# A change to a kernel

A Trainium2 kernel in raw Bass. Each change is traced through the code before it is run; then its result is given, and at the end why.

## The inputs

From the reference program:

~~~python
kernel_name = 'mk_adj_preln_d2_adj_r2_2fbaab'
_drawn_inputs = setup_inputs
def setup_inputs(seed: int=0):
    np.random.seed(seed)
    _w = jnp.asarray
    def _rec_inputs():
        import jax
        import jax.numpy as jnp
        _gk = jax.random.key(seed)
        x = -0.0005207 + 1.001 * jax.random.normal(jax.random.fold_in(_gk, 1), (4096, 128), jnp.float32)
        _a = jax.random.bernoulli(jax.random.fold_in(_gk, 2), 0.00390625, (4096, 4096))
        _a = jnp.logical_or(_a, jnp.swapaxes(_a, -1, -2))
        _a = jnp.logical_or(_a, jnp.eye(4096, dtype=bool))
        _af = _a.astype(jnp.float32)
        _af = _af * jax.random.uniform(jax.random.fold_in(_gk, 3), (4096, 4096), jnp.float32, 0.05, 5.41998)
        adj = _af
        return (x, adj)
    x, adj = _rec_inputs()
    def _L0_gnn_setup():
        import jax, jax.numpy as jnp
        import numpy as np
        N = 4096
        C = 128
        key = jax.random.key(seed)
        k1, k2, k3 = jax.random.split(key, 3)
        x = jax.random.normal(k1, (N, C), dtype=jnp.float32)
        evals = jax.random.uniform(k2, (N,), dtype=jnp.float32)
        evecs = jax.random.normal(k3, (N, N), dtype=jnp.float32)
        t = jnp.ones((1,), dtype=jnp.float32)
        return {'x': x, 'evals': evals, 'evecs': evecs, 't': t}
    _L0_gnn_all = _L0_gnn_setup()
    _L0_gnn_in = {k: v for k, v in _L0_gnn_all.items() if k in ('evals', 't')}
    del _L0_gnn_all
    def _L1_gnn_setup():
        import jax, jax.numpy as jnp
        import numpy as np
        N = 4096
        D = 128
        CUTOFF = 1.0
        MU = 1.0
        SIGMA = 0.5
        def sensitivity(r, mu, sigma):
            return jnp.exp(-(1.0 / r - 1.0 / mu) ** 2 / (2.0 * sigma * sigma))
        key = jax.random.key(seed)
        k_z, k_d, k_w = jax.random.split(key, 3)
        z = jax.random.normal(k_z, (N, D), dtype=jnp.float32)
        dist_matrix = jax.random.uniform(k_d, (N, N), dtype=jnp.float32) * 2.0 + 0.05
        W = jax.random.normal(k_w, (D, D), dtype=jnp.float32)
        B = jnp.zeros((D,), dtype=jnp.float32)
        return {'z': z, 'dist_matrix': dist_matrix, 'W': W, 'B': B}
    _L1_gnn_all = _L1_gnn_setup()
    _L1_gnn_in = {k: v for k, v in _L1_gnn_all.items() if k in ('W', 'B')}
    del _L1_gnn_all
    return {'x': x, 'adj': adj, 'L0_gnn_evals': _L0_gnn_in['evals'], 'L0_gnn_t': _L0_gnn_in['t'], 'L1_gnn_W': _L1_gnn_in['W'], 'L1_gnn_B': _L1_gnn_in['B']}
def setup_inputs(seed=0):
    import zlib
    import numpy as np
    out = dict(_drawn_inputs(seed))
    spreads = {'L1_gnn_B': (0.0, 0.8)}
    factors = {'L1_gnn_W': 8.0}
    for name, (base, spread) in spreads.items():
        noise = np.random.default_rng([zlib.crc32(name.encode()), seed]).standard_normal(out[name].shape)
        drawn = base * np.exp(spread * noise) if base else spread * noise
        out[name] = jnp.asarray(drawn.astype(out[name].dtype))
    for name, factor in factors.items():
        out[name] = (out[name] * factor).astype(out[name].dtype)
    return out
~~~

## The kernel

This version passes the check below. Parts that the changes do not touch are left out, as marked.

~~~python
import concourse.bass as bass
from concourse import mybir
from contextlib import ExitStack
def adjacency_diffusion_message_kernel(nc: bass.Bass, x_in: bass.AP, adj: bass.AP, evals: bass.AP, t_in: bass.AP,
                                       w_in: bass.AP, b_in: bass.AP, out: bass.AP):
    fp32 = mybir.dt.float32
    ALU = mybir.AluOpType
    ACT = mybir.ActivationFunctionType
    P = 128
    N, C = x_in.shape
    BLOCKS = 4
    ROWS = BLOCKS * P
    TILES = 8
    COLS = TILES * P
    CHUNKS = N // ROWS
    STRIPS = N // COLS
    UNITS = CHUNKS * STRIPS
# ... lines 18 to 28 stand in the diff
    EPS = 1e-5
# ... lines 30 to 38 stand in the diff
    ctx = ExitStack()
    with ctx:
        def sb(name, shape):
            return ctx.enter_context(nc.sbuf_tensor(name, shape, fp32))
        def sem(name):
# ... lines 44 to 64 stand in the diff
        ev_rows = sb("ev_rows", [N // P, P])
        t_sb = sb("t_sb", [P, 1])
        t_neg = sb("t_neg", [P, 1])
        coef = sb("coef", [P, N // P])
# ... lines 69 to 76 left out
        ps = ctx.enter_context(nc.psum_tensor("ps", [P, 8, 512], fp32))
        x_here = [sem(f"x_here{c}") for c in range(CHUNKS)]
        small_here = sem("small_here")
        ident_ready = sem("ident_ready")
        eps_ready = sem("eps_ready")
        t_ready = sem("t_ready")
        ev_transposed = sem("ev_transposed")
# ... lines 84 to 92 stand in the diff
        sq_done = sem("sq_done")
        exp_done = sem("exp_done")
        weight_done = sem("weight_done")
        w_stored = [sem(f"w_stored{i}") for i in range(RING)]
        w_here = [sem(f"w_here{i}") for i in range(RING)]
        spec_copied = sem("spec_copied")
        spec_turned = sem("spec_turned")
        s_ready = sem("s_ready")
        diffuse_done = sem("diffuse_done")
        message_done = sem("message_done")
        acc_copied = sem("acc_copied")
# ... lines 104 to 116 left out
        h2t_ready = sem("h2t_ready")
        msg_summed = sem("msg_summed")
        msg_ready = sem("msg_ready")
        out_ready = sem("out_ready")
        out_stored = sem("out_stored")
        def bodies(eng, phase, period, periods=BODY):
# ... lines 123 to 128 left out
        def count(phase, b, j):
            return phase * UNITS + BODY * b + j
        def late(phase, first, j, lag):
            return phase - 1 if first and j < lag else phase
        def tails(phase, b, first, j):
# ... lines 134 to 138 left out
            return [f for f in found if f[0] in (DIFFUSE, MESSAGE) and f[2] >= 1]
        def ended_strip(phase, b, first):
            if phase == SPECTRUM and not first:
                return b - 1
# ... lines 143 to 161 stand in the diff
            def period(phase, b, first, j):
                g = count(phase, b, j)
                u = BODY * b + j
                slot = j % RING
                if phase != DRAIN:
# ... lines 167 to 193 stand in the diff
                    v = BODY * bb + jj
                    sp.wait_ge(x_here[0], 16)
                    sp.wait_ge(w_stored[jj % RING], 16 * (LOADS + BODY // RING * bb + jj // RING + 1))
                    if phase == MESSAGE and first and j == 4:
                        for i in range(RING):
                            sp.wait_ge(w_stored[i], 16 * LOADS)
                    if late(phase, first, j, 4 + RING) == MESSAGE:
                        sp.wait_ge(message_done, v - RING + 1)
                    sp.dma_start(w_back[:, jj % RING],
                                 w_dram[2 * bb + jj // STRIPS, jj % STRIPS]).then_inc(w_here[jj % RING], 16)
            sp.dma_start(x[:, 0], x_chunks[0]).then_inc(x_here[0], 16)
            sp.dma_start(unit_full[:, 0], adj_full[0, 0]).then_inc(unit_here[0], 16)
            sp.dma_start(x[:, 1], x_chunks[1]).then_inc(x_here[1], 16)
            for j in range(1, BODY):
                period(SPECTRUM, 0, True, j)
                if j + 1 < CHUNKS:
                    sp.dma_start(x[:, j + 1], x_chunks[j + 1]).then_inc(x_here[j + 1], 16)
            with sp.Fori(1, BODIES) as b:
                for j in range(BODY):
                    period(SPECTRUM, b, False, j)
            bodies(sp, DIFFUSE, period)
            bodies(sp, MESSAGE, period)
# ... lines 216 to 225 stand in the diff
            pool.wait_ge(ident_ready, 1)
            nc.gpsimd.affine_select(out=ident[:, :], in_=ident[:, :], compare_op=ALU.not_equal, fill=1.0, base=0,
# ... lines 228 to 295 stand in the diff
                if not isinstance(n, int) or n >= 2:
                    act.wait_ge(rstd_done, n - 1)
                nc.scalar.activation(ln_var[:, par], mv[:, par, :, 1], ACT.Ln,
                                     bias=eps_sb[:, :]).then_inc(lnvar_done, 1)
                act.wait_ge(lnvar_done, n + 1)
                nc.scalar.activation(rstd0[:, par], ln_var[:, par], ACT.Exp, scale=-0.5).then_inc(rstd0_done, 1)
            def period(phase, b, first, j):
# ... lines 303 to 309 stand in the diff
                        par = parity(j, step)
                        if ph == DIFFUSE:
                            act.wait_ge(diffuse_done, GROUPS * STRIPS * (chunk + 1))
                        else:
                            act.wait_ge(message_done, STRIPS * (chunk + 1))
# ... lines 315 to 347 stand in the diff
            act.wait_ge(ev_transposed, 1)
            act.wait_ge(t_ready, 1)
            nc.scalar.activation(coef[:, :], ps[:, 2, 0:N // P], ACT.Exp, scale=t_neg[:, :]).then_inc(coef_ready, 1)
            rstd_start(1, 1)
            bodies(act, SPECTRUM, period)
            bodies(act, DIFFUSE, period)
            bodies(act, MESSAGE, period)
            bodies(act, DRAIN, period, 7)
# ... lines 356 to 386 stand in the diff
                for i in range(BLOCKS):
                    last = nc.vector.bn_stats(bn[:, par, i], rows[:, i])
                last.then_inc(bn_done, 1)
                dve.wait_ge(bn_done, n + 1)
                nc.vector.memset(newton[:, par, 0:1], 0.0)
                for i in range(BLOCKS):
                    last = nc.vector.bn_aggr(mv[:, par, i], bn[:, par, i])
                last.then_inc(mv_done, 1)
            def ln_apply(n, par, rows, centred):
                dve.wait_ge(rstd0_done, n + 1)
                nc.vector.tensor_tensor(newton[:, par], rstd0[:, par], rstd0[:, par], ALU.mult).then_inc(nr1_done, 1)
                dve.wait_ge(nr1_done, n + 1)
                nc.vector.scalar_tensor_tensor(out=newton[:, par], in0=mv[:, par, :, 1], scalar=EPS,
                                               in1=newton[:, par], op0=ALU.add, op1=ALU.mult).then_inc(nr2_done, 1)
# ... lines 401 to 404 left out
                nc.vector.tensor_tensor(rstd[:, par], newton[:, par], rstd0[:, par], ALU.mult).then_inc(rstd_done, 1)
                dve.wait_ge(rstd_done, n + 1)
                for i in range(BLOCKS):
                    last = nc.vector.tensor_scalar(centred[:, i], rows[:, i], mv[:, par, i, 0:1],
                                                   rstd[:, par, i:i + 1], ALU.subtract, ALU.mult)
                last.then_inc(centred_done, 1)
# ... lines 411 to 417 left out
            def period(phase, b, first, j):
                strip = ended_strip(phase, b, first)
                if strip is not None and j == 2:
                    dve.wait_ge(spec_turned, strip + 1)
                    dve.wait_ge(coef_ready, 1)
                    nc.vector.tensor_tensor(
                        s[:, bass.ds(strip * TILES, TILES), :],
                        ps[:, 2:4, :].rearrange("p a (t c) -> p (a t) c", c=C),
                        coef[:, bass.ds(strip * TILES, TILES)].unsqueeze(2).broadcast_to([P, TILES, C]),
# ... lines 427 to 434 stand in the diff
                        dve.wait_ge(x1_ready, chunk + 1)
                        ln_stats(CHUNKS + chunk, par, x[:, chunk])
# ... lines 437 to 451 stand in the diff
                if phase == SPECTRUM and first and j + 2 < CHUNKS:
                    ln_x_stats(j + 2)
# ... lines 454 to 460 stand in the diff
            bodies(dve, MESSAGE, period)
# ... lines 462 to 486 stand in the diff
                elif j == 0:
                    pe.wait_ge(spec_copied, b)
                for i in range(BLOCKS):
                    for half in range(2):
                        last = nc.tensor.matmul(ps[:, half, :], h[:, j, i, :],
                                                unit_full[:, j % RING, i, half * 512:(half + 1) * 512],
                                                start=(j == 0 and i == 0), stop=(j == BODY - 1 and i == BLOCKS - 1))
                last.then_inc(spectrum_used, 1)
                strip_tail(phase, b, first, j)
            def strip_tail(phase, b, first, j):
                strip = ended_strip(phase, b, first)
                if strip is None or j != 1:
                    return
                pe.wait_ge(spec_copied, strip + 1)
# ... lines 501 to 526 stand in the diff
                    pe.wait_ge(acc_copied, 2 * b + acc - 1)
                for t in range(2):
                    tile = 2 * q + t
                    last = nc.tensor.matmul(ps[:, acc, :], s[:, strip * TILES + tile, :], adj_t[:, j % 2, tile, :],
# ... lines 531 to 543 stand in the diff
                for i in range(BLOCKS):
                    last = nc.tensor.transpose(ps[:, bank, i * P:(i + 1) * P], acc_t[:, i * P:(i + 1) * P],
                                               ident[:, :])
                last.then_inc(acc_turned, 1)
# ... lines 548 to 554 stand in the diff
                        turn_acc(ph, chunk, bank)
                    if (ph, step) == (DIFFUSE, 3):
                        pe.wait_ge(centred_done, CHUNKS + chunk + 1)
# ... lines 558 to 578 stand in the diff
            def message_sum(phase, b, first, j):
                ph = late(phase, first, j, MSG_LAG)
                if ph != MESSAGE:
                    return
                g = count(phase, b, j) - MSG_LAG
                jj = (j - MSG_LAG) % BODY
                bb = b if j >= MSG_LAG else (BODIES - 1 if first else b - 1)
                strip, acc, slot = jj % STRIPS, jj // STRIPS, jj % RING
                if strip == 0:
# ... lines 588 to 619 stand in the diff
            bodies(pe, DIFFUSE, diffuse_period)
            bodies(pe, MESSAGE, message_period)
            bodies(pe, DRAIN, drain_period, 7)
_INS = ["x", "adj", "L0_gnn_evals", "L0_gnn_t", "L1_gnn_W", "L1_gnn_B"]
def kernel(**inputs):
# ... lines 625 to 634 left out
    rows, cols = arrays["in_x_dram"].shape
# ... lines 636 to 639 left out
~~~

## The check

Each version is built for the chip and then run in the instruction-level simulator with its race detector on. The run must end, and the outputs must be finite and agree with the reference within bounds. A version can fail by a data race, a semaphore race, a deadlock, NaN or inf, wrong values, a read of memory that it has not written, or a refusal by the build. The simulator fills memory that was never written with NaN and refuses most reads of bytes that still belong to an earlier tile.

## Change 1, to the kernel above

~~~diff
--- before.py
+++ after.py
@@ -18,11 +18,13 @@
     BODY = 8
     BODIES = UNITS // BODY
     SPECTRUM, DIFFUSE, MESSAGE, DRAIN = range(4)
-    N_W = {SPECTRUM: 2, DIFFUSE: 3, MESSAGE: 3}
-    FIRST_W = {SPECTRUM: 0, DIFFUSE: 2, MESSAGE: 5}
+    N_W = {SPECTRUM: 2, DIFFUSE: 2, MESSAGE: 4}
+    FIRST_W = {SPECTRUM: 0, DIFFUSE: 2, MESSAGE: 4}
     STORED = FIRST_W[MESSAGE]
-    W_MAX = max(N_W.values())
-    GROUPS = 4
+    GROUPS = TILES // 2
+    QUADS = 4
+    B32 = 32
+    R_BLOCKS = ROWS // B32
     RING = 4
     LOADS = UNITS // RING
     MSG_LAG = 4
@@ -30,9 +32,11 @@
     T_MIN = 1e-8
     R_TINY = float(2.0 ** -30)
     SIGN_OFF = 0x7FFFFFFF
-    assert N_W[SPECTRUM] == 2 and FIRST_W[DIFFUSE] == N_W[SPECTRUM]
+    assert N_W[SPECTRUM] == N_W[DIFFUSE] == FIRST_W[DIFFUSE] == 2 and TILES * B32 * QUADS == COLS
     assert STORED == N_W[SPECTRUM] + N_W[DIFFUSE] and STORED + N_W[MESSAGE] == TILES
     adj_full = adj.rearrange("(n b p) (k c) -> n k p b c", b=BLOCKS, p=P, c=COLS)
+    adj_quads = adj.rearrange("(n r i) (k q c) -> n k q i r c", r=R_BLOCKS, i=B32, q=QUADS, c=COLS // QUADS)
+    ev_quads = evals.rearrange("(k q t j) -> k t q j", q=QUADS, t=TILES, j=B32)
     x_chunks = x_in.rearrange("(n b p) c -> n p b c", b=BLOCKS, p=P)
     out_chunks = out.rearrange("(n b p) c -> n p b c", b=BLOCKS, p=P)
     w_dram = nc.dram_tensor("weights_t", [CHUNKS, STRIPS, P, STORED, ROWS], fp32).ap()
@@ -44,21 +48,27 @@
             return ctx.enter_context(nc.semaphore(name))
         unit = sb("unit", [P, RING, BLOCKS * COLS])
         unit_full = unit[:, :, :].rearrange("p r (b c) -> p r b c", b=BLOCKS)
-        MSG_COLS = N_W[MESSAGE] * P
-        E_PART = BLOCKS * MSG_COLS
-        unit_msg = unit[:, :, 0:E_PART].rearrange("p r (b c) -> p r b c", b=BLOCKS)
+        unit_quads = unit[:, :, :].rearrange("p r (b c) -> p r b c", b=R_BLOCKS)
+        MSG_COLS = N_W[MESSAGE] * B32
+        E_PART = R_BLOCKS * MSG_COLS
+        unit_msg = unit[:, :, 0:E_PART].rearrange("p r (b c) -> p r b c", b=R_BLOCKS)
         w_back = unit[:, :, E_PART:E_PART + STORED * ROWS].rearrange("p r (t n) -> p r t n", t=STORED)
         x = sb("x", [P, CHUNKS, BLOCKS, C])
         h = sb("h", [P, CHUNKS, BLOCKS, C])
-        msg = h
-        s = sb("s", [P, N // P, C])
+        msg = h[:, :, :, :].rearrange("p n b c -> p (n b) c")
         adj_t = sb("adj_t", [P, 2, TILES, ROWS])
-        mag = sb("mag", [P, RING, W_MAX, ROWS])
-        weight = sb("weight", [P, RING, W_MAX, ROWS])
-        spec_t = sb("spec_t", [P, COLS])
+        work = sb("work", [P, 4, RING * 2 * ROWS])
+        s = work[:, 0, :].rearrange("p (t c) -> p t c", c=C)
+        def ring(first, n_quarters):
+            return work[:, first:first + n_quarters, :].rearrange("p a (r n) -> p (a r) n", n=ROWS * N_W[MESSAGE]
+                                                                  if n_quarters == 2 else 2 * ROWS)
+        stage = work[:, 2, 0:2 * 2 * ROWS].rearrange("p (r n) -> p r n", r=2)
+        mag = {SPECTRUM: ring(1, 1), DIFFUSE: ring(1, 1), MESSAGE: ring(0, 2)}
+        weight = {SPECTRUM: ring(3, 1), DIFFUSE: ring(3, 1), MESSAGE: ring(2, 2)}
+        spec_t = sb("spec_t", [P, TILES, P])
         acc_t = sb("acc_t", [P, ROWS])
         h2 = sb("h2", [P, BLOCKS, C])
-        h2_t = sb("h2_t", [P, ROWS])
+        h2_t = sb("h2_t", [P, TILES, P])
         ident = sb("ident", [P, P])
         w_sb = sb("w_sb", [C, C])
         b_sb = sb("b_sb", [P, C])
@@ -84,9 +94,12 @@
         coef_ready = sem("coef_ready")
         unit_here = [sem(f"unit_here{i}") for i in range(RING)]
         spectrum_used = sem("spectrum_used")
-        turned = [sem(f"turned{i}") for i in range(3)]
-        copied = [sem(f"copied{i}") for i in range(3)]
+        turned = sem("turned")
+        copied = sem("copied")
+        diffuse_turned = sem("diffuse_turned")
+        message_turned = sem("message_turned")
         mag_done = sem("mag_done")
+        abs_done = sem("abs_done")
         ln_done = sem("ln_done")
         inv_done = sem("inv_done")
         z_done = sem("z_done")
@@ -143,19 +156,18 @@
             if phase == DIFFUSE and first:
                 return STRIPS - 1
             return None
-        def copied_count(phase, u):
-            if phase == DIFFUSE:
-                return GROUPS * u + (FIRST_W[DIFFUSE] + N_W[DIFFUSE] - 1) // 2 + 1
-            return u + 1
         def w_tiles(phase):
             first_tile = FIRST_W[DIFFUSE] if phase == DIFFUSE else 0
             return slice(first_tile, first_tile + N_W[phase])
+        def from_adj(ph):
+            return adj_t[:, :, w_tiles(ph), :].rearrange("p s t n -> p s (t n)")
+        unit_tiles = unit[:, :, :].rearrange("p r (bq t j) -> p r t bq j", t=TILES, j=B32)
+        def strip_of(phase, b, first, j, step):
+            return b - 1 if not first else BODIES - 1
         def parity(j, step):
             return 1 if step == j else 0
-        def tail_bank(phase, chunk_parity, last):
-            if phase == MESSAGE:
-                return chunk_parity
-            return 1 if last else 2 + chunk_parity
+        def tail_bank(phase, chunk_parity):
+            return chunk_parity + (2 if phase == DIFFUSE else 0)
         block = ctx.enter_context(nc.Block())
         @block.sync
         def _(sp):
@@ -167,27 +179,33 @@
                     old = late(phase, first, j, RING)
                     if old == SPECTRUM:
                         sp.wait_ge(spectrum_used, g - RING + 1)
+                        sp.wait_ge(z_done, g - RING + 1)
                     elif old == DIFFUSE:
-                        sp.wait_ge(turned[DIFFUSE], GROUPS * (g - RING - UNITS) + GROUPS)
+                        sp.wait_ge(diffuse_turned, GROUPS * (g - RING - UNITS) + GROUPS)
                     elif old == MESSAGE:
-                        sp.wait_ge(turned[MESSAGE], u - RING + 1)
+                        sp.wait_ge(message_turned, u - RING + 1)
                     if phase == SPECTRUM:
-                        src, dst = adj_full[j, b], unit_full[:, slot]
-                    elif phase == DIFFUSE:
-                        src, dst = adj_full[2 * b + j // STRIPS, j % STRIPS], unit_full[:, slot]
+                        sp.dma_start(unit_full[:, slot], adj_full[j, b]).then_inc(unit_here[slot], 16)
                     else:
-                        src = adj_full[2 * b + j // STRIPS, j % STRIPS][:, :, STORED * P:COLS]
-                        dst = unit_msg[:, slot]
-                    sp.dma_start(dst, src).then_inc(unit_here[slot], 16)
-                ph = late(phase, first, j, 7)
-                if ph in (SPECTRUM, DIFFUSE):
+                        for q in range(QUADS):
+                            src = adj_quads[2 * b + j // STRIPS, j % STRIPS, q]
+                            dst = unit_quads if phase == DIFFUSE else unit_msg
+                            if phase == MESSAGE:
+                                src = src[:, :, STORED * B32:TILES * B32]
+                            sp.dma_start(dst[q * B32:(q + 1) * B32, slot], src).then_inc(unit_here[slot], 16)
+                if late(phase, first, j, BODY) == SPECTRUM:
+                    bb = BODIES - 1 if first else b - 1
+                    sp.wait_ge(copied, BODY * bb + j + 1)
+                    sp.dma_start(w_dram[j, bb][:, 0:N_W[SPECTRUM], :],
+                                 stage[:, j % 2].rearrange("p (t n) -> p t n", n=ROWS)).then_inc(w_stored[j % RING], 16)
+                if late(phase, first, j, 7) == DIFFUSE:
                     jj = (j - 7) % BODY
                     bb = b if j >= 7 else (BODIES - 1 if first else b - 1)
-                    chunk, strip = (jj, bb) if ph == SPECTRUM else (2 * bb + jj // STRIPS, jj % STRIPS)
-                    f = FIRST_W[ph]
-                    sp.wait_ge(weight_done, count(ph, bb, jj) + 1)
-                    sp.dma_start(w_dram[chunk, strip][:, f:f + N_W[ph], :],
-                                 weight[:, jj % RING, 0:N_W[ph], :]).then_inc(w_stored[jj % RING], 16)
+                    f = FIRST_W[DIFFUSE]
+                    sp.wait_ge(weight_done, count(DIFFUSE, bb, jj) + 1)
+                    sp.dma_start(w_dram[2 * bb + jj // STRIPS, jj % STRIPS][:, f:f + N_W[DIFFUSE], :],
+                                 weight[DIFFUSE][:, jj % RING].rearrange("p (t n) -> p t n", n=ROWS))\
+                        .then_inc(w_stored[jj % RING], 16)
                 if late(phase, first, j, 4) == MESSAGE:
                     jj = (j - 4) % BODY
                     bb = b if j >= 4 else (BODIES - 1 if first else b - 1)
@@ -216,10 +234,6 @@
             bodies(sp, DRAIN, period, 4)
         @block.gpsimd
         def _(pool):
-            pool.dma_start(ev_rows[:, :], evals.rearrange("(t p) -> t p", p=P)).then_inc(small_here, 16)
-            pool.dma_start(t_sb[:, :], t_in.partition_broadcast(P)).then_inc(small_here, 16)
-            pool.dma_start(w_sb[:, :], w_in).then_inc(small_here, 16)
-            pool.dma_start(b_sb[:, :], b_in.partition_broadcast(P)).then_inc(small_here, 16)
             nc.gpsimd.memset(tiny_sb[:, :], R_TINY).then_inc(eps_ready, 1)
             nc.gpsimd.memset(eps_sb[:, :], EPS).then_inc(eps_ready, 1)
             nc.gpsimd.memset(ident[:, :], 0.0).then_inc(ident_ready, 1)
@@ -228,68 +242,79 @@
                                     pattern=[[-1, P]], channel_multiplier=1).then_inc(ident_ready, 1)
         @block.scalar
         def _(act):
-            def copy_unit(phase, b, first, j, q):
-                g = count(phase, b, j)
+            def copy_unit(phase, b, first, j):
+                if late(phase, first, j, 4) != SPECTRUM:
+                    return
+                jj = (j - 4) % BODY
+                bb = b if j >= 4 else (BODIES - 1 if first else b - 1)
+                if not (phase == SPECTRUM and first and j < 6):
+                    old = (j - 6) % BODY
+                    ob = b if j >= 6 else (BODIES - 1 if first else b - 1)
+                    act.wait_ge(w_stored[old % RING], 16 * (BODY // RING * ob + old // RING + 1))
+                act.wait_ge(turned, BODY * bb + jj + 1)
+                bank, n = 4 + 2 * (jj % 2), N_W[SPECTRUM]
+                nc.scalar.activation(stage[:, jj % 2], ps[:, bank:bank + n, :].rearrange("p t n -> p (t n)"),
+                                     ACT.Copy).then_inc(copied, 1)
+            def mag_unit(phase, b, first, j):
                 u = BODY * b + j
-                if not (phase == SPECTRUM and first and j < 2):
-                    act.wait_ge(z_done, g - 1)
-                if phase == DIFFUSE:
-                    if not (first and j < 2):
-                        act.wait_ge(diffuse_done, GROUPS * (u - 2) + q + 1)
-                    act.wait_ge(turned[DIFFUSE], GROUPS * u + q + 1)
-                    bank, tile, n = 4 + 2 * (q % 2), 2 * q, 2
-                elif phase == SPECTRUM:
-                    act.wait_ge(turned[SPECTRUM], u + 1)
-                    bank, tile, n = 4 + 2 * (j % 2), 0, N_W[SPECTRUM]
-                else:
-                    if first and j < 2:
-                        act.wait_ge(diffuse_done, GROUPS * (UNITS - 2 + j) + GROUPS)
-                    act.wait_ge(turned[MESSAGE], u + 1)
-                    bank, tile, n = (2 if j % 2 else 5), 0, N_W[MESSAGE]
-                nc.scalar.activation(adj_t[:, j % 2, tile:tile + n, :], ps[:, bank:bank + n, :],
-                                     ACT.Copy).then_inc(copied[phase], 1)
+                act.wait_ge(diffuse_turned, GROUPS * u + FIRST_W[DIFFUSE] // 2 + 1)
+                act.wait_ge(weight_done, UNITS + u - RING + 1)
+                nc.scalar.activation(mag[DIFFUSE][:, j % RING], from_adj(DIFFUSE)[:, j % 2],
+                                     ACT.Abs).then_inc(abs_done, 1)
             def ln_unit(phase, b, first, j):
                 ph = late(phase, first, j, 1)
                 if ph not in (SPECTRUM, DIFFUSE, MESSAGE):
                     return
                 g = count(phase, b, j) - 1
-                slot, n = (j - 1) % RING, N_W[ph]
-                act.wait_ge(mag_done, g + 1)
+                slot = (j - 1) % RING
+                if ph == SPECTRUM:
+                    act.wait_ge(mag_done, g + 1)
+                elif ph == DIFFUSE:
+                    act.wait_ge(abs_done, g - UNITS + 1)
+                else:
+                    act.wait_ge(mag_done, g - UNITS + 1)
                 old = late(phase, first, j, 1 + RING)
-                if old in (SPECTRUM, DIFFUSE):
-                    bb = b if j >= 1 + RING else (b - 1 if not first else BODIES - 1)
-                    act.wait_ge(w_stored[slot],
-                                16 * (LOADS * old + BODY // RING * bb + ((j - 1 - RING) % BODY) // RING + 1))
+                bb = b if j >= 1 + RING else (b - 1 if not first else BODIES - 1)
+                loads = BODY // RING * bb + ((j - 1 - RING) % BODY) // RING + 1
+                if old == SPECTRUM:
+                    act.wait_ge(turned, g - RING + 1)
+                elif old == DIFFUSE and ph == DIFFUSE:
+                    act.wait_ge(w_stored[slot], 16 * (LOADS + loads))
+                elif old == DIFFUSE and j == 1:
+                    for i in (2, 3):
+                        act.wait_ge(w_stored[i], 16 * LOADS)
+                elif old == DIFFUSE and j in (3, 4):
+                    for i in (2 * (j - 3), 2 * (j - 3) + 1):
+                        act.wait_ge(w_stored[i], 16 * 2 * LOADS)
                 elif old == MESSAGE:
                     act.wait_ge(message_done, g - RING - MESSAGE * UNITS + 1)
-                nc.scalar.activation(weight[:, slot, 0:n, :], mag[:, slot, 0:n, :], ACT.Ln,
+                nc.scalar.activation(weight[ph][:, slot], mag[ph][:, slot], ACT.Ln,
                                      bias=tiny_sb[:, :]).then_inc(ln_done, 1)
             def square_unit(phase, b, first, j):
                 ph = late(phase, first, j, 2)
                 if ph not in (SPECTRUM, DIFFUSE, MESSAGE):
                     return
                 g = count(phase, b, j) - 2
-                slot, n = (j - 2) % RING, N_W[ph]
+                slot = (j - 2) % RING
                 act.wait_ge(z_done, g + 1)
-                nc.scalar.activation(weight[:, slot, 0:n, :], mag[:, slot, 0:n, :],
-                                     ACT.Square).then_inc(sq_done, 1)
+                nc.scalar.activation(weight[ph][:, slot], mag[ph][:, slot], ACT.Square).then_inc(sq_done, 1)
             def inv_unit(phase, b, first, j):
                 ph = late(phase, first, j, 1)
                 if ph not in (SPECTRUM, DIFFUSE, MESSAGE):
                     return
                 g = count(phase, b, j) - 1
-                slot, n = (j - 1) % RING, N_W[ph]
+                slot = (j - 1) % RING
                 act.wait_ge(ln_done, g + 1)
-                nc.scalar.activation(weight[:, slot, 0:n, :], weight[:, slot, 0:n, :], ACT.Exp,
+                nc.scalar.activation(weight[ph][:, slot], weight[ph][:, slot], ACT.Exp,
                                      scale=-1.0).then_inc(inv_done, 1)
             def exp_unit(phase, b, first, j):
                 ph = late(phase, first, j, 2)
                 if ph not in (SPECTRUM, DIFFUSE, MESSAGE):
                     return
                 g = count(phase, b, j) - 2
-                slot, n = (j - 2) % RING, N_W[ph]
+                slot = (j - 2) % RING
                 act.wait_ge(sq_done, g + 1)
-                nc.scalar.activation(weight[:, slot, 0:n, :], weight[:, slot, 0:n, :], ACT.Exp,
+                nc.scalar.activation(weight[ph][:, slot], weight[ph][:, slot], ACT.Exp,
                                      scale=-2.0).then_inc(exp_done, 1)
             def rstd_start(n, par):
                 act.wait_ge(mv_done, n + 1)
@@ -303,7 +328,9 @@
                 strip = ended_strip(phase, b, first)
                 if strip is not None and j == 0:
                     act.wait_ge(spectrum_used, BODY * (strip + 1))
-                    nc.scalar.activation(spec_t[:, :], ps[:, 0:2, :], ACT.Copy).then_inc(spec_copied, 1)
+                    nc.scalar.activation(spec_t[:, :, :].rearrange("p t (q j) -> p q t j", q=QUADS),
+                                         ps[:, 0:2, :].rearrange("p a (q t j) -> p (a q) t j", q=2, t=TILES),
+                                         ACT.Copy).then_inc(spec_copied, 1)
                 for ph, chunk, step in tails(phase, b, first, j):
                     n = chunk + (CHUNKS if ph == MESSAGE else 0)
                     if (ph, step) in ((DIFFUSE, 1), (MESSAGE, 4)):
@@ -315,33 +342,32 @@
                         act.wait_ge(acc_turned, n)
                         nc.scalar.activation(acc_t[:, :], ps[:, par, :], ACT.Copy).then_inc(acc_copied, 1)
                     if (ph, step) == (DIFFUSE, 4):
-                        bank = tail_bank(DIFFUSE, parity(j, step), ph != phase and parity(j, step) == 1)
+                        par = parity(j, step)
                         act.wait_ge(h2_turned, chunk + 1)
-                        nc.scalar.activation(h2_t[:, :], ps[:, bank, :], ACT.Relu).then_inc(h2t_ready, 1)
+                        nc.scalar.activation(
+                            h2_t[:, :, :].rearrange("p t (a q j) -> p a q t j", a=2, q=2)[:, par],
+                            ps[:, tail_bank(ph, par), :].rearrange("p (q t j) -> p q t j", q=2, t=TILES), ACT.Relu).then_inc(h2t_ready, 1)
                     if (ph, step) == (MESSAGE, 6):
                         act.wait_ge(out_ready, chunk + 1)
                         act.dma_start(out_chunks[chunk], x[:, chunk]).then_inc(out_stored, 16)
+                copy_unit(phase, b, first, j)
+                ln_unit(phase, b, first, j)
+                square_unit(phase, b, first, j)
+                inv_unit(phase, b, first, j)
+                exp_unit(phase, b, first, j)
                 if phase == DIFFUSE:
-                    copy_unit(phase, b, first, j, 0)
-                    ln_unit(phase, b, first, j)
-                    copy_unit(phase, b, first, j, 1)
-                    square_unit(phase, b, first, j)
-                    copy_unit(phase, b, first, j, 2)
-                    inv_unit(phase, b, first, j)
-                    copy_unit(phase, b, first, j, 3)
-                    exp_unit(phase, b, first, j)
-                else:
-                    if phase != DRAIN:
-                        copy_unit(phase, b, first, j, 0)
-                    ln_unit(phase, b, first, j)
-                    square_unit(phase, b, first, j)
-                    inv_unit(phase, b, first, j)
-                    exp_unit(phase, b, first, j)
+                    mag_unit(phase, b, first, j)
                 for ph, chunk, step in tails(phase, b, first, j):
                     if (ph, step) == (DIFFUSE, 2):
                         rstd_start(CHUNKS + chunk, parity(j, step))
                 if phase == SPECTRUM and first and j + 2 < CHUNKS:
                     rstd_start(j + 2, j % 2)
+            for k in range(STRIPS):
+                act.dma_start(ev_rows[k * TILES:(k + 1) * TILES, :].rearrange("t (q j) -> t q j", q=QUADS),
+                              ev_quads[k]).then_inc(small_here, 16)
+            act.dma_start(t_sb[:, :], t_in.partition_broadcast(P)).then_inc(small_here, 16)
+            act.dma_start(w_sb[:, :], w_in).then_inc(small_here, 16)
+            act.dma_start(b_sb[:, :], b_in.partition_broadcast(P)).then_inc(small_here, 16)
             nc.scalar.preload_act_table_set("natural_log_exp_and_others")
             act.wait_ge(eps_ready, 2)
             rstd_start(0, 0)
@@ -356,31 +382,70 @@
             act.wait_ge(out_stored, 16 * CHUNKS)
         @block.vector
         def _(dve):
+            def diffuse_turn(b, first, j, q):
+                u = BODY * b + j
+                if q == 0:
+                    dve.wait_ge(unit_here[j % RING],
+                                16 * (LOADS + QUADS * (BODY // RING * b + j // RING + 1)))
+                if not (first and j < 2):
+                    dve.wait_ge(diffuse_done, GROUPS * (u - 2) + q + 1)
+                if q * 2 == FIRST_W[DIFFUSE] and not (first and j < 2):
+                    dve.wait_ge(z_done, UNITS + u - 1)
+                src = unit_quads[:, j % RING, :, 2 * q * B32:(2 * q + 2) * B32].rearrange("p r (t i) -> p t r i", t=2)
+                dst = adj_t[:, j % 2, 2 * q:2 * q + 2, :].rearrange("p t (r i) -> p t r i", i=B32)
+                nc.vector.transpose(dst, src).then_inc(diffuse_turned, 1)
+            def message_turn(b, first, j):
+                dve.wait_ge(unit_here[j % RING],
+                            16 * (LOADS + QUADS * (LOADS + BODY // RING * b + j // RING + 1)))
+                if first and j < 2:
+                    dve.wait_ge(diffuse_done, GROUPS * (UNITS - 1 + j))
+                dve.wait_ge(z_done, 2 * UNITS + BODY * b + j - 1)
+                for q in range(N_W[MESSAGE] // 2):
+                    src = unit_msg[:, j % RING, :, 2 * q * B32:(2 * q + 2) * B32]\
+                        .rearrange("p r (t i) -> p t r i", t=2)
+                    dst = adj_t[:, j % 2, 2 * q:2 * q + 2, :].rearrange("p t (r i) -> p t r i", i=B32)
+                    last = nc.vector.transpose(dst, src)
+                last.then_inc(message_turned, 1)
             def mag_unit(phase, b, first, j):
-                if phase == DRAIN:
-                    return
-                u, n = BODY * b + j, N_W[phase]
-                dve.wait_ge(copied[phase], copied_count(phase, u))
-                nc.vector.tensor_scalar(mag[:, j % RING, 0:n, :].bitcast(mybir.dt.int32),
-                                        adj_t[:, j % 2, w_tiles(phase), :].bitcast(mybir.dt.int32),
-                                        SIGN_OFF, None, ALU.bitwise_and).then_inc(mag_done, 1)
+                u = BODY * b + j
+                dst = mag[phase][:, j % RING]
+                if not (phase == SPECTRUM and first and j < RING):
+                    dve.wait_ge(weight_done, count(phase, b, j) - RING + 1)
+                if phase == SPECTRUM:
+                    dve.wait_ge(unit_here[j % RING], 16 * (BODY // RING * b + j // RING + 1))
+                    dst = dst.rearrange("p (t bq j) -> p t bq j", t=N_W[SPECTRUM], j=B32)
+                    src = unit_tiles[:, j % RING, 0:N_W[SPECTRUM]]
+                else:
+                    dve.wait_ge(message_turned, u + 1)
+                    if first and j == 0:
+                        dve.wait_ge(diffuse_done, GROUPS * UNITS)
+                    src = from_adj(phase)[:, j % 2]
+                nc.vector.tensor_scalar(dst.bitcast(mybir.dt.int32), src.bitcast(mybir.dt.int32), SIGN_OFF, None,
+                                        ALU.bitwise_and).then_inc(mag_done, 1)
             def z_unit(phase, b, first, j):
                 ph = late(phase, first, j, 1)
                 if ph not in (SPECTRUM, DIFFUSE, MESSAGE):
                     return
-                g, slot, n = count(phase, b, j) - 1, (j - 1) % RING, N_W[ph]
+                g, slot = count(phase, b, j) - 1, (j - 1) % RING
                 dve.wait_ge(inv_done, g + 1)
-                nc.vector.scalar_tensor_tensor(out=mag[:, slot, 0:n, :], in0=adj_t[:, (j - 1) % 2, w_tiles(ph), :],
-                                               scalar=1.0, in1=weight[:, slot, 0:n, :], op0=ALU.subtract,
-                                               op1=ALU.mult).then_inc(z_done, 1)
+                if ph == SPECTRUM:
+                    rows = [(unit_tiles[:, slot, t],
+                             *(buf[ph][:, slot, t * ROWS:(t + 1) * ROWS].rearrange("p (bq j) -> p bq j", j=B32)
+                               for buf in (mag, weight))) for t in range(N_W[SPECTRUM])]
+                else:
+                    rows = [(from_adj(ph)[:, (j - 1) % 2], mag[ph][:, slot], weight[ph][:, slot])]
+                for r, z, inv in rows:
+                    last = nc.vector.scalar_tensor_tensor(out=z, in0=r, scalar=1.0, in1=inv, op0=ALU.subtract,
+                                                          op1=ALU.mult)
+                last.then_inc(z_done, 1)
             def mask_unit(phase, b, first, j):
                 ph = late(phase, first, j, 3)
                 if ph not in (SPECTRUM, DIFFUSE, MESSAGE):
                     return
-                g, slot, n = count(phase, b, j) - 3, (j - 3) % RING, N_W[ph]
+                g, slot = count(phase, b, j) - 3, (j - 3) % RING
                 dve.wait_ge(exp_done, g + 1)
-                nc.vector.scalar_tensor_tensor(out=weight[:, slot, 0:n, :], in0=mag[:, slot, 0:n, :], scalar=0.0,
-                                               in1=weight[:, slot, 0:n, :], op0=ALU.is_lt,
+                nc.vector.scalar_tensor_tensor(out=weight[ph][:, slot], in0=mag[ph][:, slot], scalar=0.0,
+                                               in1=weight[ph][:, slot], op0=ALU.is_lt,
                                                op1=ALU.mult).then_inc(weight_done, 1)
             def ln_stats(n, par, rows):
                 nc.vector.memset(newton[:, par, 1:2], 0.0)
@@ -427,8 +492,7 @@
                         ALU.mult).then_inc(s_ready, 1)
                 for ph, chunk, step in tails(phase, b, first, j):
                     par = parity(j, step)
-                    bank = ps[:, tail_bank(ph, par, ph != phase and par == 1), :]\
-                        .rearrange("p (b c) -> p b c", c=C)
+                    bank = ps[:, tail_bank(ph, par), :].rearrange("p (b c) -> p b c", c=C)
                     if (ph, step) == (DIFFUSE, 2):
                         dve.wait_ge(acc_turned, chunk + 1)
                         nc.vector.tensor_tensor(x[:, chunk], x[:, chunk], bank, ALU.add).then_inc(x1_ready, 1)
@@ -437,15 +501,29 @@
                     if (ph, step) == (DIFFUSE, 3):
                         dve.wait_ge(h2_turned, chunk)
                         ln_apply(CHUNKS + chunk, par, x[:, chunk], h2)
-                    if (ph, step) == (DIFFUSE, 5):
-                        dve.wait_ge(msg_summed, chunk + 1)
-                        nc.vector.tensor_tensor(msg[:, chunk], bank, b_sb[:, :].unsqueeze(1).broadcast_to([P, BLOCKS, C]),
+                    if (ph, step, par) == (DIFFUSE, 5, 1):
+                        k = strip_of(phase, b, first, j, step)
+                        dve.wait_ge(msg_summed, k + 1)
+                        nc.vector.tensor_tensor(msg[:, bass.ds(k * TILES, TILES), :],
+                                                ps[:, 4:6, :].rearrange("p a (t c) -> p (a t) c", c=C),
+                                                b_sb[:, :].unsqueeze(1).broadcast_to([P, TILES, C]),
                                                 ALU.add).then_inc(msg_ready, 1)
                     if (ph, step) == (MESSAGE, 5):
                         dve.wait_ge(acc_turned, CHUNKS + chunk + 1)
                         nc.vector.tensor_tensor(x[:, chunk], x[:, chunk], bank, ALU.add).then_inc(out_ready, 1)
-                mag_unit(phase, b, first, j)
+                if phase == DIFFUSE:
+                    diffuse_turn(b, first, j, 0)
+                    diffuse_turn(b, first, j, 1)
+                    z_unit(phase, b, first, j)
+                    diffuse_turn(b, first, j, 2)
+                    mask_unit(phase, b, first, j)
+                    diffuse_turn(b, first, j, 3)
+                    return
+                if phase == MESSAGE:
+                    message_turn(b, first, j)
                 mask_unit(phase, b, first, j)
+                if phase != DRAIN:
+                    mag_unit(phase, b, first, j)
                 if phase == SPECTRUM and first and j + 1 < CHUNKS:
                     ln_x_apply(j + 1)
                 z_unit(phase, b, first, j)
@@ -454,7 +532,7 @@
             ln_x_stats(0)
             ln_x_stats(1)
             ln_x_apply(0)
-            dve.wait_ge(small_here, 64)
+            dve.wait_ge(small_here, 16 * (STRIPS + 3))
             nc.vector.tensor_scalar(t_neg[:, :], t_sb[:, :], T_MIN, -1.0, ALU.max, ALU.mult).then_inc(t_ready, 1)
             bodies(dve, SPECTRUM, period)
             bodies(dve, DIFFUSE, period)
@@ -462,25 +540,22 @@
             bodies(dve, DRAIN, period, 7)
         @block.tensor
         def _(pe):
-            def unit_arrived(phase, b, j):
-                pe.wait_ge(unit_here[j % RING], 16 * (LOADS * phase + BODY // RING * b + j // RING + 1))
             def turn_unit(phase, b, first, j):
-                u = BODY * b + j
-                bank = 4 + 2 * (j % 2) if phase == SPECTRUM else (2 if j % 2 else 5)
-                src = unit_full if phase == SPECTRUM else unit_msg
-                if not (first and j < 2):
-                    pe.wait_ge(copied[phase], u - 1)
-                elif phase == MESSAGE:
-                    pe.wait_ge(copied[DIFFUSE], GROUPS * UNITS)
-                    if j == 1:
-                        pe.wait_ge(msg_ready, CHUNKS - 1)
-                for t in range(N_W[phase]):
+                if late(phase, first, j, 4) != SPECTRUM:
+                    return
+                jj = (j - 4) % BODY
+                bb = b if j >= 4 else (BODIES - 1 if first else b - 1)
+                pe.wait_ge(weight_done, BODY * bb + jj + 1)
+                if not (phase == SPECTRUM and first and j < 6):
+                    pe.wait_ge(copied, BODY * bb + jj - 1)
+                for t in range(N_W[SPECTRUM]):
                     for i in range(BLOCKS):
-                        last = nc.tensor.transpose(ps[:, bank + t, i * P:(i + 1) * P],
-                                                   src[:, j % RING, i, t * P:(t + 1) * P], ident[:, :])
-                last.then_inc(turned[phase], 1)
+                        at = t * ROWS + i * P
+                        last = nc.tensor.transpose(ps[:, 4 + 2 * (jj % 2) + t, i * P:(i + 1) * P],
+                                                   weight[SPECTRUM][:, jj % RING, at:at + P], ident[:, :])
+                last.then_inc(turned, 1)
             def spectrum_period(phase, b, first, j):
-                unit_arrived(phase, b, j)
+                pe.wait_ge(unit_here[j % RING], 16 * (BODY // RING * b + j // RING + 1))
                 turn_unit(phase, b, first, j)
                 if first:
                     pe.wait_ge(h_ready, j + 1)
@@ -501,26 +576,15 @@
                 pe.wait_ge(coef_ready, 1)
                 for t in range(TILES):
                     last = nc.tensor.transpose(ps[:, 2 + t // 4, (t % 4) * P:(t % 4 + 1) * P],
-                                               spec_t[:, t * P:(t + 1) * P], ident[:, :])
+                                               spec_t[:, t, :], ident[:, :])
                 last.then_inc(spec_turned, 1)
-            def diffuse_turn(b, first, j, q):
-                u = BODY * b + j
-                n = GROUPS * u + q
-                if first and j == 0 and q < 2:
-                    pe.wait_ge(copied[SPECTRUM], UNITS)
-                else:
-                    pe.wait_ge(copied[DIFFUSE], n - 1)
-                for t in range(2):
-                    for i in range(BLOCKS):
-                        c = (2 * q + t) * P
-                        last = nc.tensor.transpose(ps[:, 4 + 2 * (q % 2) + t, i * P:(i + 1) * P],
-                                                   unit_full[:, j % RING, i, c:c + P], ident[:, :])
-                last.then_inc(turned[DIFFUSE], 1)
             def diffuse_sum(b, first, j, q):
                 u = BODY * b + j
                 strip = j % STRIPS
                 acc = j // STRIPS
-                pe.wait_ge(copied[DIFFUSE], GROUPS * u + q + 1)
+                pe.wait_ge(diffuse_turned, GROUPS * u + q + 1)
+                if q == 0 and first and j == 0:
+                    pe.wait_ge(spec_copied, STRIPS)
                 if q == 0 and first and j < STRIPS:
                     pe.wait_ge(s_ready, strip + 1)
                 if q == 0 and strip == 0 and not first:
@@ -531,13 +595,6 @@
                                             start=(strip == 0 and tile == 0),
                                             stop=(strip == STRIPS - 1 and tile == TILES - 1))
                 last.then_inc(diffuse_done, 1)
-            def diffuse_sum_late(phase, b, first, j, q):
-                if q >= 2:
-                    diffuse_sum(b, first, j, q - 2)
-                elif j > 0:
-                    diffuse_sum(b, first, j - 1, q + 2)
-                elif not first:
-                    diffuse_sum(b - 1, False, BODY - 1, q + 2)
             def turn_acc(ph, chunk, bank):
                 n = chunk + (CHUNKS if ph == MESSAGE else 0)
                 pe.wait_ge(acc_copied, n + 1)
@@ -548,7 +605,7 @@
             def chunk_tails(phase, b, first, j):
                 for ph, chunk, step in tails(phase, b, first, j):
                     par = parity(j, step)
-                    bank = tail_bank(ph, par, ph != phase and par == 1)
+                    bank = tail_bank(ph, par)
                     if (ph, step) == (DIFFUSE, 1):
                         if first and ph == phase:
                             pe.wait_ge(s_ready, STRIPS)
@@ -558,21 +615,22 @@
                         for i in range(BLOCKS):
                             last = nc.tensor.transpose(ps[:, bank, i * P:(i + 1) * P], h2[:, i], ident[:, :])
                         last.then_inc(h2_turned, 1)
-                    if (ph, step) == (DIFFUSE, 4):
+                    if (ph, step, par) == (DIFFUSE, 4, 1):
+                        k = strip_of(phase, b, first, j, step)
                         pe.wait_ge(h2t_ready, chunk + 1)
-                        for i in range(BLOCKS):
-                            last = nc.tensor.matmul(ps[:, bank, i * P:(i + 1) * P], h2_t[:, i * P:(i + 1) * P],
+                        if ph == phase and first:
+                            pe.wait_ge(copied, UNITS)
+                        for t in range(TILES):
+                            last = nc.tensor.matmul(ps[:, 4 + t // 4, (t % 4) * P:(t % 4 + 1) * P],
+                                                    h2_t[:, t, :],
                                                     w_sb[:, :], start=True, stop=True)
                         last.then_inc(msg_summed, 1)
                     if (ph, step) == (MESSAGE, 4):
                         turn_acc(ph, chunk, bank)
             def diffuse_period(phase, b, first, j):
-                unit_arrived(phase, b, j)
+                turn_unit(phase, b, first, j)
                 for q in range(GROUPS):
-                    diffuse_turn(b, first, j, q)
-                    if first and j == 0 and q == 2:
-                        pe.wait_ge(spec_copied, STRIPS)
-                    diffuse_sum_late(phase, b, first, j, q)
+                    diffuse_sum(b, first, j, q)
                     if q == 1:
                         strip_tail(phase, b, first, j)
                         chunk_tails(phase, b, first, j)
@@ -588,32 +646,27 @@
                     if first and phase == MESSAGE:
                         pe.wait_ge(acc_copied, CHUNKS - 1)
                     else:
-                        pe.wait_ge(msg_ready, CHUNKS)
+                        pe.wait_ge(acc_copied, CHUNKS)
                 if first and phase == MESSAGE:
-                    pe.wait_ge(msg_ready, 2 * strip + 2)
+                    pe.wait_ge(msg_ready, strip + 1)
                 pe.wait_ge(w_here[slot], 16 * (BODY // RING * bb + jj // RING + 1))
                 for t in range(STORED):
-                    nc.tensor.matmul(ps[:, acc, :], msg[:, 2 * strip + t // 4, t % 4, :], w_back[:, slot, t, :],
+                    nc.tensor.matmul(ps[:, acc, :], msg[:, strip * TILES + t, :], w_back[:, slot, t, :],
                                      start=(strip == 0 and t == 0), stop=False)
                 pe.wait_ge(weight_done, g + 1)
                 for t in range(STORED, TILES):
-                    last = nc.tensor.matmul(ps[:, acc, :], msg[:, 2 * strip + t // 4, t % 4, :],
-                                            weight[:, slot, t - STORED, :],
+                    last = nc.tensor.matmul(ps[:, acc, :], msg[:, strip * TILES + t, :],
+                                            weight[MESSAGE][:, slot, (t - STORED) * ROWS:(t - STORED + 1) * ROWS],
                                             start=False, stop=(strip == STRIPS - 1 and t == TILES - 1))
                 last.then_inc(message_done, 1)
             def message_period(phase, b, first, j):
-                if first and j == 0:
-                    diffuse_sum(BODIES - 1, False, BODY - 1, 2)
-                    diffuse_sum(BODIES - 1, False, BODY - 1, 3)
-                unit_arrived(phase, b, j)
-                turn_unit(phase, b, first, j)
                 message_sum(phase, b, first, j)
                 chunk_tails(phase, b, first, j)
             def drain_period(phase, b, first, j):
                 message_sum(phase, b, first, j)
                 chunk_tails(phase, b, first, j)
             pe.wait_ge(ident_ready, 2)
-            pe.wait_ge(small_here, 64)
+            pe.wait_ge(small_here, 16 * (STRIPS + 3))
             nc.tensor.transpose(ps[:, 2, 0:N // P], ev_rows[:, :], ident[0:N // P, 0:N // P])\
                 .then_inc(ev_transposed, 1)
             bodies(pe, SPECTRUM, spectrum_period)
~~~

### Trace

1. The hunks, in order.
 - Constants: `N_W` 2/2/4, `FIRST_W` 0/2/4, so `STORED` = 4. New: `QUADS`, `B32`, `R_BLOCKS` = 16, `adj_quads`, `ev_quads`.
 - SBUF: `work` (4 quarters of 4096 fp32) holds `s`, `stage`, `mag`, `weight`; `msg` aliases `h`; `spec_t` and `h2_t` change shape.
 - Semaphores: single `turned`/`copied`; `diffuse_turned`, `message_turned`, `abs_done`. `tail_bank` gives 2/3 for DIFFUSE and 0/1 for MESSAGE.
 - SP: four loads per DIFFUSE or MESSAGE unit; the SPECTRUM store comes from `stage`, 8 periods late.
 - Pool loses its DMAs, ACT gains them, and `small_here` totals 7·16.
 - ACT: `copy_unit` at lag 4, Abs for DIFFUSE, new waits in `ln_unit`, permuted copies.
 - DVE: 32×32 transposes, mag and z from `unit` in SPECTRUM, message add by strip.
 - PE: transposes weights instead of adj; no half-unit lag; message matmuls go to banks 4,5.

2. Space. unit 64 KiB, x 16, h 16, adj_t 32, work 64, spec_t 4, acc_t 2, h2 2, h2_t 4 make 204 KiB. ident, w_sb, b_sb and ev_rows add 2, giving 210944 B. coef, t_sb and t_neg add 136 B. The omitted lines hold small statistics tiles. About 212992 B are usable, so roughly 1.9 KB remains. The declarations themselves are not printed.

3. Do the permutations agree? The load puts adj[n·512+r·32+i, k·1024+q·256+c] at partition q·32+i. The block transpose yields dst[q·32+j, t, r·32+i], which is column q·256+t·32+j, row r·32+i. `spec_t` view `p t (q j) -> p q t j` reads columns (a q) t j, the same map. `ev_quads` is (k q t j), the same. `h2_t` with a=par gives (a q) over the 1024 rows of two chunks, the same. In SPECTRUM, `unit_tiles` bq = b·4+q, so a 128-wide piece at t·512+b·128 is (q j) of row block b; after the PE transpose the row is b·128+p. All four agree.

4. Load counts. SPECTRUM gives 8·16 per slot and DIFFUSE 64 per unit. The DIFFUSE wait at b=0, j=0 is 16·(8+4) = 192, the full sum; MESSAGE starts at 16·(8+32+4). A slot's next load waits for `diffuse_turned` or `message_turned`, whose producer passed the full count. SPECTRUM's loads wait on both readers, `spectrum_used` and `z_done`.

5. Stage ring. `copy_unit` in period g handles unit g-4 and waits for the store of g-6, which SP issues in period g+2. Is there a cycle? SP's load g+2 needs unit g-2's `spectrum_used` and `z_done`; z(g-2) is in DVE period g-1 and inv in ACT period g-1. Neither needs ACT period g. At the boundary, ACT D0 wants unit 26, stored at SP D2 (`z_done` 31). ACT D1 wants unit 27, SP D3, `z_done` 32, which is DVE D0 after ACT D0's inv. ACT D3 wants unit 29, SP D5, `diffuse_turned` 8, which is DVE D1. No cycle.

6. Weight slots. In SPECTRUM, ln(g) waits for `turned` g-3, so unit g-4 is transposed. In DIFFUSE it waits for the store of unit g-4, issued at SP period g+3; that load needs turn g-1. At MESSAGE j=0 the formula gives 16·(8+6+0+1), unit 27 of slot 3: right.

7. Quarter aliasing at MESSAGE. mag slots 0,1 lie over `s`: `diffuse_done` 128 is waited at j=0. Slot 2 lies over D slots 0,1: at j=2 `weight_done` 63 covers units 60,61. Slot 3 at j=3 waits 64. Weight slot 0 lies over `stage`: ln at j=1 waits `w_stored[2]` and `[3]` ≥ 128, the stores of units 30 and 31. Slot 1 lies on unused bytes. Slots 2 and 3 lie over D weights: ln at j=3 and j=4 waits for 256 on slots 0,1 and then 2,3. D unit 31 is stored at SP M6, whose load needs `message_turned` 3 (DVE M2) and `weight_done` 64 (DVE M2). Its earlier `w_back` transfers need only stored units. ACT M4 is not upstream.

8. adj_t. `diffuse_turn` waits for `diffuse_done` 4(u-2)+q+1 and, for q=1, `z_done` 32+u-1. z follows abs and ln, so ACT's read is over as well. Abs waits for `diffuse_turned` 4u+2, which contains tiles 2,3. MESSAGE waits for `diffuse_done` 124 and 128 at j=0,1 and for `z_done` 64+u-1. At j=1 that is 64, made by DVE's own M0.

9. Banks 4,5. The first message matmul is at DIFFUSE b=1, j=4, par 1. The guard `if ph == phase and first: pe.wait_ge(copied, UNITS)` never fires, because par 1 in a first body belongs to the earlier phase. Does ACT's last copy race with it? SP waits for `copied` 32 at DIFFUSE first j=7, then issues the b=1 loads. Those feed `unit_here`, then `diffuse_turned`, then PE's `diffuse_sum`. That chain orders it through semaphores.
 Strip k+1 rewrites banks 4,5 after DVE's read in period 5. PE has since waited for later `diffuse_turned` values, and the VectorE queue is strict FIFO by the Trainium skill's PSUM page. At MESSAGE j=4 the same holds.

10. Banks 0 to 3. PE's first DIFFUSE sum waits for `spec_copied` 4. Bank 2 takes tails after `s_ready` 4. Reusing bank 2 at j=5 follows the `h2t_ready` wait at j=4, which covers the even chunk's Relu. Bank 3 is reused at j=1, after the same wait. MESSAGE sums open bank 0 after `acc_copied` 7 and bank 1 after 8. The remaining waits there depend on `tails`, which is partly left out.

11. Messages. `msg_ready` strip+1 at MESSAGE j=7 needs 4, which is DVE M5. That needs PE M4's tail, reached after `weight_done` 65 (DVE M3). `msg` over `h` begins in DIFFUSE b=1, when PE has long finished `h`. No deadlock.

12. Operands. The transposes are fp32, SBUF to SBUF, three free dims, same partitions, 32-multiples. The Trainium skill's VectorE page gives VectorE 32×32 block transposes; it does not state a dimension limit. Abs is in `exp_and_others`, a filler function by the ScalarE page. PE operands have 128 columns or 512, or 32 in the `ev_rows` transpose, within a bank. STT inputs start at partition 0.

13. Values at a zero entry: z ≈ -2^30, the square is finite, exp gives 0, and the mask keeps it finite.

14. Weighing. No fault was found. The riskiest access is PE's write of banks 4,5 with its guard dead; it is closed by SP's `sp.wait_ge(copied, BODY * bb + j + 1)` ahead of the b=1 loads. Residual risk lies in the multi-dimensional transposes and the tight space. The forecast is a pass.

Verdict before the run: it passes the check (chance of passing: 77 in 100).

### Result

The version passed the check.

## Why change 1 passed

A near version failed with a data race:

~~~text
RaceCondition: Single-core race (core 0)
WRITE(adj_t) without proper synchronization with prior op READ(adj_t) which is DVE instruction #289, but this WRITE is only synchronized with DVE instructions through #288.
Prior Instruction I-2263 : DVE TensorScalarPtr wait:S[inv_done]>=33 out=[dt.float32@work_set+4096:[[16384, 128], [1, 1024]]] in=[dt.float32@adj_t_set+1024:[[8192, 128], [1, 1024]], 1, dt.float32@work_set+12288:[[16384, 128], [1, 1024]]] op0=AluOpType.subtract reverse0=False op1=AluOpType.mult reverse1=False apply_transpose=False is_tensor_scalar_addr=False is_scalar_tensor_tensor=True is_tensor_tensor_scan=False negate_second_output=False  update:S[z_done]++1
[cut]
~~~

From that version to this one:

~~~diff
--- before.py
+++ after.py
@@ -100,4 +100,5 @@
         message_turned = sem("message_turned")
         mag_done = sem("mag_done")
+        abs_done = sem("abs_done")
         ln_done = sem("ln_done")
         inv_done = sem("inv_done")
@@ -260,5 +261,5 @@
                 act.wait_ge(weight_done, UNITS + u - RING + 1)
                 nc.scalar.activation(mag[DIFFUSE][:, j % RING], from_adj(DIFFUSE)[:, j % 2],
-                                     ACT.Abs).then_inc(mag_done, 1)
+                                     ACT.Abs).then_inc(abs_done, 1)
             def ln_unit(phase, b, first, j):
                 ph = late(phase, first, j, 1)
@@ -267,5 +268,10 @@
                 g = count(phase, b, j) - 1
                 slot = (j - 1) % RING
-                act.wait_ge(mag_done, g + 1)
+                if ph == SPECTRUM:
+                    act.wait_ge(mag_done, g + 1)
+                elif ph == DIFFUSE:
+                    act.wait_ge(abs_done, g - UNITS + 1)
+                else:
+                    act.wait_ge(mag_done, g - UNITS + 1)
                 old = late(phase, first, j, 1 + RING)
                 bb = b if j >= 1 + RING else (b - 1 if not first else BODIES - 1)
@@ -385,5 +391,5 @@
                     dve.wait_ge(diffuse_done, GROUPS * (u - 2) + q + 1)
                 if q * 2 == FIRST_W[DIFFUSE] and not (first and j < 2):
-                    dve.wait_ge(mag_done, UNITS + u - 1)
+                    dve.wait_ge(z_done, UNITS + u - 1)
                 src = unit_quads[:, j % RING, :, 2 * q * B32:(2 * q + 2) * B32].rearrange("p r (t i) -> p t r i", t=2)
                 dst = adj_t[:, j % 2, 2 * q:2 * q + 2, :].rearrange("p t (r i) -> p t r i", i=B32)
@@ -394,4 +400,5 @@
                 if first and j < 2:
                     dve.wait_ge(diffuse_done, GROUPS * (UNITS - 1 + j))
+                dve.wait_ge(z_done, 2 * UNITS + BODY * b + j - 1)
                 for q in range(N_W[MESSAGE] // 2):
                     src = unit_msg[:, j % RING, :, 2 * q * B32:(2 * q + 2) * B32]\
~~~

The easiest place to break was the reuse of `adj_t`. In DIFFUSE, VectorE now writes it by `nc.vector.transpose` and reads tiles 2 and 3 again in `z_unit`. Unit u=2 overwrites slot 0 at q=1, and `dve.wait_ge(z_done, UNITS + u - 1)` gives 33, so unit 0's z read is complete.

The near version waited for `mag_done` 33 there. That increment came from ACT's `ACT.Abs` on unit 0, which precedes ln, inv and z and says nothing about the z read. Its message shows that read: I-2263 waits `inv_done` >= 33, reads `adj_t_set+1024` with 1024 elements (slot 0, tiles 2 and 3) and raises `z_done`. The write reached only DVE #288, one short of #289. The write's own id is cut; it is likely the u=2, q=1 transpose.

The deciding rule comes from the message: a VectorE write over a prior VectorE read needs that read's completion, and program order did not count. The skill's VectorE page warns of same-engine read-after-write, not this write-after-read, so harm on a chip is unclear and not run.

MESSAGE has the same guard, `dve.wait_ge(z_done, 2 * UNITS + BODY * b + j - 1)`: 63 at j=0, 64 at j=1. The near version lacked it; that omission alone was not run.

The trace in hindsight. Step 8 decided it: it names both `z_done` waits and recounts 32+u-1 and 64+u-1 correctly, and it places `z_done` 64 in DVE's M0. 

Step 14 ranked banks 4,5 as the riskiest access, while the near run broke at `adj_t`. Steps 9 and 10 rest on left-out lines of `tails`. Step 9 also orders DVE's read of banks 4,5 by a later `diffuse_turned`, using FIFO order; the simulator accepted this, which does not settle the chip. Step 12 left the transpose's dimension limit open and step 2 left the small tiles uncounted; the build settles both. The counts in steps 5, 6, 7 and 11 recompute as written.

To carry over. When a producer moves onto the engine that also reads the ring buffer, check that each overwrite waits for the completion of the last read of that slot, not only for an earlier stage such as the Abs that feeds it.
